# A change to a kernel

A Trainium2 kernel in Tile for eight cores. Each change is traced through the code before it is run; then its result is given, and at the end why.

## The inputs

From the reference program:

~~~python
kernel_name = 'mk_conv_seq_d4_conv_nchw256_d85dd5'
~~~

The reference program's inputs, by name, type and shape, before any split over the cores:

~~~text
x: bfloat16 [1, 256, 64, 64]
L0_conv_Wf: bfloat16 [256, 256]
L0_conv_Wg: bfloat16 [256, 256]
L0_conv_Wh: bfloat16 [256, 256]
L0_conv_Wv: bfloat16 [256, 256]
L0_conv_Wm: bfloat16 [256, 256]
L1_conv_wq: bfloat16 [32, 256]
L1_conv_bq: bfloat16 [32]
L1_conv_wk: bfloat16 [32, 256]
L1_conv_bk: bfloat16 [32]
L1_conv_wv: bfloat16 [256, 256]
L1_conv_bv: bfloat16 [256]
L1_conv_gamma: bfloat16 [1]
L2_conv_Wq: bfloat16 [256, 256]
L2_conv_bq: bfloat16 [256]
L2_conv_Wk: bfloat16 [256, 256]
L2_conv_bk: bfloat16 [256]
L2_conv_Wv: bfloat16 [256, 256]
L2_conv_bv: bfloat16 [256]
L2_conv_Wo: bfloat16 [256, 256]
L2_conv_bo: bfloat16 [256]
L3_conv_g_w: bfloat16 [128, 256]
L3_conv_g_b: bfloat16 [128]
L3_conv_theta_w: bfloat16 [128, 256]
L3_conv_theta_b: bfloat16 [128]
L3_conv_phi_w: bfloat16 [128, 256]
L3_conv_phi_b: bfloat16 [128]
L3_conv_W_w: bfloat16 [256, 128]
L3_conv_W_b: bfloat16 [256]
~~~

## The kernel

This version passes the check below.

~~~python
import concourse.bass as bass
from concourse import mybir
from concourse.kernels.custom_comms.mesh import tile_mesh_allgather_device, tile_mesh_alltoall_device
from concourse.masks import make_identity
AF = mybir.ActivationFunctionType
ALU = mybir.AluOpType
BF = mybir.dt.bfloat16
F32 = mybir.dt.float32
RG = [list(range(8))]
BANK = 2048
KEYS = [0, 1, 2, 3]
def input_shard_spec():
    return {}
class Acc:
    def __init__(self, total, make):
        self.tile = None
        self.total = total
        self.done = 0
        self.make = make
        self.group = None
def when_done(accs, fn):
    g = [len(accs), fn]
    for a in accs:
        a.group = g
def mix(a, b):
    t = [((i + 0.5) / len(a), 0, x) for i, x in enumerate(a)] + [((i + 0.5) / len(b), 1, x) for i, x in enumerate(b)]
    return [x for _, _, x in sorted(t, key=lambda y: y[:2])]
class Kern:
    def __init__(self, tc, ins, outs):
        self.tc, self.nc, self.ins, self.out = tc, tc.nc, ins, outs[0]
        self.queue = []
        self.pending = []
        self.par = 0
        self.posts = []
        self.fill = []
        self.sbanks = ((0, 3), (3, 3))
        self.n = 0
        self.kv = {}
    def name(self, s):
        self.n += 1
        return f"{s}{self.n}"
    def ps(self, bank, shape, dt=F32, nm="m"):
        return self.psum.tile(shape, dt, name=self.name(nm), offset=bank * BANK)
    def sb(self, shape, dt, nm):
        return self.const.tile(shape, dt, name=nm)
    def tmp(self, shape, dt, tag, bufs=2):
        return self.work.tile(shape, dt, name=self.name(tag), tag=tag, bufs=bufs)
    def unit(self, banks):
        nc = self.nc
        S = self.ps(self.sbanks[self.par][0], [128, len(banks) * 512], nm="S")
        self.par ^= 1
        runs = []
        for b, bank in enumerate(banks):
            i = 0
            while i < len(bank):
                j = i + 1
                while j < len(bank) and bank[j]["id"] == bank[i]["id"] and bank[j]["qc"] == bank[j - 1]["qc"] + 128:
                    j += 1
                runs.append((i, b, (j - i) * 128, bank[i]))
                i = j
        for i, b, n, pc in sorted(runs, key=lambda r: (r[0], r[1])):
            o = b * 512 + i * 128
            nc.tensor.matmul(S[:, o : o + n], pc["k"], pc["q"](pc["qc"], n), start=True, stop=True)
        used = sum(len(b) for b in banks) * 128
        P = self.tmp([128, 1536], BF, "P", 4)
        bias = banks[0][0].get("bias")
        if bias is None:
            nc.scalar.activation(P[:, :used], S[:, :used], AF.Exp)
        else:
            nc.scalar.activation(P[:, :used], S[:, :used], AF.Exp, bias=bias)
        self.pending.append([
            (P[:, b * 512 + i * 128 : b * 512 + i * 128 + 128], pc["pv"]) for b, bank in enumerate(banks) for i, pc in enumerate(bank)
        ])
        if len(self.pending) > 2:
            self.pv()
        if self.posts:
            self.posts[0][0] -= 1
            if self.posts[0][0] <= 0:
                self.posts.pop(0)[1]()
        elif self.fill:
            self.fill.pop(0)()
    def pv(self):
        for lhsT, (acc, (lo, hi), rhs) in self.pending.pop(0):
            if acc.tile is None:
                acc.tile = acc.make()
            acc.done += 1
            self.nc.tensor.matmul(acc.tile[:, lo:hi], lhsT, rhs, start=acc.done == 1, stop=acc.done == acc.total)
            if acc.done == acc.total and acc.group:
                acc.group[0] -= 1
                if acc.group[0] == 0:
                    acc.group[1]()
    def emit(self):
        n = self.sbanks[self.par][1]
        k = 1
        while k < min(n, len(self.queue)) and self.queue[k][0].get("bias") is self.queue[0][0].get("bias"):
            k += 1
        u, self.queue = self.queue[:k], self.queue[k:]
        self.unit(u)
    def attend(self, banks):
        self.queue += banks
        while len(self.queue) >= self.sbanks[self.par][1]:
            self.emit()
    def finish(self, accs):
        while any(a.done < a.total for a in accs):
            if self.queue:
                self.emit()
            else:
                self.pv()
    def step(self):
        if self.posts:
            self.posts.pop(0)[1]()
        elif self.queue:
            self.emit()
        else:
            self.pv()
    def need(self, layer, keys):
        for p in keys:
            while (layer, p) not in self.kv:
                self.step()
    def evac_T(self, srcs, dst, bank, rows=128, eng=None):
        nc = self.nc
        pt = self.ps(bank, [128, len(srcs), rows], BF, "pt")
        for i, s in enumerate(srcs):
            nc.tensor.transpose(pt[:, i, :], s, self.ident[:rows, :rows])
        if eng is nc.scalar:
            nc.scalar.copy(dst, pt[:])
        else:
            nc.vector.tensor_copy(dst, pt[:])
    def load_w(self, key, nm, eng=None):
        o, c = self.ins[key].shape
        P = min(o, 128)
        t = self.sb([P, max(1, o // 128), c], BF, nm + "_n")
        (eng or self.nc.sync).dma_start(t[:], self.ins[key][:, :].rearrange("(k p) c -> p k c", p=P))
        return t
    def wT(self, nat, nm, bank, eng=None):
        P, ko, c = nat.shape
        t = self.sb([128, c // 128, ko * P], BF, nm + "T")
        srcs = [nat[:, k, kc * 128 : (kc + 1) * 128] for kc in range(c // 128) for k in range(ko)]
        self.evac_T(srcs, t[:].rearrange("p a (k o) -> p (a k) o", k=ko), bank, P, eng)
        return t
    def col(self, key, nm, rep=1):
        nc = self.nc
        n = self.ins[key].shape[0]
        p = min(n, 128)
        raw = self.sb([p * rep, max(1, n // 128)], BF, nm + "_r")
        for r in range(rep):
            nc.sync.dma_start(raw[r * p : (r + 1) * p, :], self.ins[key][:].rearrange("(k p) -> p k", p=p))
        f = self.sb([p * rep, max(1, n // 128)], F32, nm)
        nc.vector.tensor_copy(f[:], raw[:])
        return f, raw
    def run(self):
        tc = self.tc
        with tc.sbuf_pool(name="const", bufs=1) as self.const, tc.sbuf_pool(name="work", bufs=2) as self.work, tc.psum_pool(
            name="ps", bufs=1
        ) as self.psum:
            with tc.manual_schedule(engines={mybir.EngineType.PE, mybir.EngineType.Activation}):
                self.body()
    def body(self):
        nc, ins = self.nc, self.ins
        sb = self.sb
        Wf = self.load_w("L0_conv_Wf", "Wf", nc.scalar)
        Wg = self.load_w("L0_conv_Wg", "Wg", nc.scalar)
        pid = nc.sync.partition_id()
        xf = ins["x"][0].rearrange("c h w -> c (h w)")
        xs = sb([128, 2, 16, 32], BF, "xs")
        for kc in range(2):
            v = xf[kc * 128 : (kc + 1) * 128, :].rearrange("c (nb n) -> c nb n", n=256)
            nc.sync.dma_start(xs[:, kc], v[:, :, bass.ds(pid * 32, 32)])
        Wh = self.load_w("L0_conv_Wh", "Wh")
        xo = sb([128, 2, 4, 128], BF, "xo")
        for kc in range(2):
            v = xf[kc * 128 : (kc + 1) * 128, :].rearrange("c (p m) -> c p m", p=4)
            nc.sync.dma_start(xo[:, kc], v[:, :, bass.ds(pid * 128, 128)])
        xo = xo[:].rearrange("c k p m -> c k (p m)")
        warm = sb([128, 512], BF, "warm")
        nc.vector.memset(warm[:].bitcast(F32), 0.0)
        self.ident = sb([128, 128], BF, "ident")
        make_identity(nc, self.ident[:])
        KZ = sb([128, 16, 256], BF, "KZ")
        QT = sb([128, 4, 8, 8, 16], BF, "QT")
        kzf = KZ[:].rearrange("p a b -> p (a b)").bitcast(F32)
        qzf = QT[:].rearrange("d p r o n -> d (p r o n)").bitcast(F32)
        nc.vector.memset(kzf[:, 0:512], 0.0)
        nc.vector.memset(qzf[:, 0:512], 0.0)
        nc.vector.memset(kzf[:, 512:2048], 0.0)
        nc.gpsimd.memset(qzf[:, 512:2048], 0.0)
        V0 = sb([128, 2, 16, 33], BF, "V0")
        nc.gpsimd.memset(V0[:, :, :, 32:33], 1.0)
        s0 = 32.0 ** -0.5
        def spin(n):
            pw = self.ps(5, [128, 512])
            for i in range(n):
                nc.tensor.matmul(pw[:], warm[:, 0:128], warm[:], start=True, stop=True)
        spin(4)
        WfT = self.wT(Wf, "Wf", 0, nc.scalar)
        WgT = self.wT(Wg, "Wg", 1)
        spin(5)
        def qproj(p, hf, bank, split=False):
            pq = self.ps(bank, [32, 16, 32])
            for nb in range(16):
                for kc in range(2):
                    o = p * 64 + hf * 32
                    nc.tensor.matmul(pq[:, nb], xs[:, kc, nb], WfT[:, kc, o : o + 32], start=kc == 0, stop=kc == 1)
            dst = QT[0:32, p, hf * 4 : hf * 4 + 4].rearrange("d r o n -> d (r o) n")
            src = pq[:].rearrange("d n x -> d x n")
            if split:
                nc.scalar.activation(dst[:, 0:16], src[:, 0:16], AF.Copy, scale=s0)
                nc.vector.tensor_scalar(dst[:, 16:32], src[:, 16:32], s0, None, ALU.mult)
            else:
                nc.vector.tensor_scalar(dst, src, s0, None, ALU.mult)
        def kproj(i, bank, split=False):
            pk = self.ps(bank, [32, 2, 256])
            for j in range(2):
                for kc in range(2):
                    nc.tensor.matmul(pk[:, j], xs[:, kc, 2 * i + j], WgT[:, kc, :], start=kc == 0, stop=kc == 1)
            dst = KZ[0:32, 2 * i : 2 * i + 2, :]
            if split:
                nc.scalar.copy(dst[:, 0], pk[:, 0])
                nc.vector.tensor_copy(dst[:, 1], pk[:, 1])
            else:
                nc.vector.tensor_copy(dst, pk[:])
        W = {}
        def vprep():
            W["h"] = self.wT(Wh, "Wh", 6)
        def vproj(oc, bank):
            pv = self.ps(bank, [128, 16, 32])
            for kc in range(2):
                nc.tensor.matmul(
                    pv[:].rearrange("o a b -> o (a b)"),
                    W["h"][:, kc, oc * 128 : (oc + 1) * 128],
                    xs[:, kc].rearrange("c a b -> c (a b)"),
                    start=kc == 0, stop=kc == 1,
                )
            nc.vector.tensor_copy(V0[:, oc, :, 0:32], pv[:])
        qproj(0, 0, 6, True)
        kproj(0, 7, True)
        vprep()
        def pre1():
            kproj(1, 7)
            vproj(0, 6)
        def pre2():
            kproj(2, 7)
            vproj(1, 6)
        stats = sb([128, 56], F32, "stats")
        wnat = {}
        for key, nm in (
            ("L0_conv_Wv", "Wv0"), ("L0_conv_Wm", "Wm0"), ("L1_conv_wq", "wq1"), ("L1_conv_wk", "wk1"), ("L1_conv_wv", "wv1"),
        ):
            wnat[nm] = self.load_w(key, nm)
        W["bk1"], _ = self.col("L1_conv_bk", "bk1", 4)
        bv1, _ = self.col("L1_conv_bv", "bv1")
        gr = sb([128, 1], BF, "gam_r")
        nc.sync.dma_start(gr[:], ins["L1_conv_gamma"][:].unsqueeze(0).broadcast_to([128, 1]))
        for key, nm in (
            ("L2_conv_Wq", "q2"), ("L2_conv_Wk", "k2"), ("L2_conv_Wv", "v2"), ("L2_conv_Wo", "o2"),
            ("L3_conv_theta_w", "t3"), ("L3_conv_phi_w", "p3"), ("L3_conv_g_w", "g3"), ("L3_conv_W_w", "w3"),
        ):
            wnat[nm] = self.load_w(key, nm)
        def prep_out0a():
            W["v0"] = self.wT(wnat["Wv0"], "Wv0", 7)
        def prep_out0b():
            t = sb([128, 2, 256], BF, "WvmT")
            pw = self.ps(7, [128, 2, 256])
            for hd in range(2):
                for m in range(2):
                    nc.tensor.matmul(pw[:, hd], wnat["Wm0"][:, m, hd * 128 : (hd + 1) * 128], W["v0"][:, m, :], start=m == 0, stop=m == 1)
            nc.vector.tensor_copy(t[:], pw[:])
            W["vm"] = t
        def rep4(nm, out):
            def f():
                t = self.wT(wnat[nm], nm, 7)
                r = sb([128, 2, 4, 32], BF, nm + "r")
                for i in range(4):
                    nc.vector.tensor_copy(r[:, :, i, :], t[:])
                W[out] = r
            return f
        def prep1b():
            gm = sb([128, 1], F32, "gam")
            nc.vector.tensor_copy(gm[:], gr[:])
            gbv = sb([128, 2], F32, "gbv")
            nc.vector.tensor_scalar(gbv[:], bv1[:], gm[:, 0:1], None, ALU.mult)
            W["gam"], W["gbv"] = gm, gbv
        def prepw(nm, out=None):
            def f():
                W[out or nm] = self.wT(wnat[nm], nm, 7)
            return f
        def bias_through(nm, wT, b, braw, n):
            pb = self.ps(7, [128, 2])
            for ch in range(2):
                for kc in range(n):
                    nc.tensor.matmul(pb[:, ch : ch + 1], wT[:, kc, ch * 128 : (ch + 1) * 128], braw[:, kc : kc + 1], start=kc == 0, stop=kc == n - 1)
            t = sb([128, 2], F32, nm)
            nc.vector.tensor_tensor(t[:], pb[:], b[:], ALU.add)
            return t
        def prep2():
            W["bq2"], _ = self.col("L2_conv_bq", "bq2")
            _, bvr = self.col("L2_conv_bv", "bv2")
            bo, _ = self.col("L2_conv_bo", "bo2")
            W["bo2"] = bias_through("bo2p", W["o2"], bo, bvr, 2)
        def prep3():
            W["bt3"], _ = self.col("L3_conv_theta_b", "bt3")
            _, bgr = self.col("L3_conv_g_b", "bg3")
            bw, _ = self.col("L3_conv_W_b", "bw3")
            W["bo3"] = bias_through("bo3p", W["w3"], bw, bgr, 1)
        self.fill = [pre1, pre2] + [lambda i=i: kproj(i, 7) for i in range(3, 8)] + [
            lambda: qproj(0, 1, 7),
            prep_out0a, prep_out0b, prep1b, rep4("wq1", "q1"), rep4("wk1", "k1"), prepw("wv1", "v1"),
            lambda: qproj(1, 0, 7), lambda: qproj(1, 1, 7),
            prepw("q2"), prepw("k2"), prepw("v2"),
            lambda: qproj(2, 0, 7), lambda: qproj(2, 1, 7),
            prepw("o2"), prep2, prepw("t3"), prepw("p3"), prepw("g3"), prepw("w3"), prep3,
            lambda: qproj(3, 0, 7), lambda: qproj(3, 1, 7),
        ]
        fills = {1: 16, 2: 21, 3: 30}
        nfill = len(self.fill)
        X = {i: sb([128, 2, 512], F32, f"X{i}") for i in (1, 2, 3)}
        XB = {i: sb([128, 2, 512], BF, f"XB{i}") for i in (1, 2, 3)}
        q1 = sb([128, 512], BF, "q1t")
        q2 = sb([128, 2, 512], BF, "q2t")
        q3 = sb([128, 512], BF, "q3t")
        kv = self.kv
        sh3 = sb([128, 1], F32, "sh3")
        nc.gpsimd.memset(sh3[:], -24.0)
        def gather(key, blocks, src, w):
            n = len(blocks)
            dst = sb([128, 8, n, w], BF, self.name("kv"))
            tile_mesh_allgather_device(
                self.tc, dst[:].rearrange("p r n w -> p r (n w)"), src[:].rearrange("p n w -> p (n w)"),
                "R p f -> S p R f", replica_groups=RG,
            )
            for i, p in enumerate(blocks):
                kv[key, p] = dst[:, :, i, :]
        def rng(blocks):
            return slice(blocks[0] * 128, blocks[-1] * 128 + 128)
        def proj1(p):
            xb, sl = XB[1], rng([p])
            src = sb([128, 1, 386], BF, f"kvs1_{p}")
            nc.gpsimd.memset(src[:, :, 384:386], 1.0)
            pp = self.ps(7, [128, 384])
            for kc in range(2):
                nc.tensor.matmul(pp[:, 0:128], W["q1"][:, kc].rearrange("c a b -> c (a b)"), xb[:, kc, sl], start=kc == 0, stop=kc == 1)
            for kc in range(2):
                nc.tensor.matmul(pp[:, 128:384], xb[:, kc, sl], W["v1"][:, kc, :], start=kc == 0, stop=kc == 1)
            nc.vector.tensor_copy(src[:, 0, 0:384], pp[:])
            gather(1, [p], src, 386)
        def projq1(p):
            sl = rng([p])
            pp = self.ps(7, [128, 128])
            for kc in range(2):
                nc.tensor.matmul(pp[:], W["k1"][:, kc].rearrange("c a b -> c (a b)"), XB[1][:, kc, sl], start=kc == 0, stop=kc == 1)
            nc.vector.tensor_scalar(q1[:, sl], pp[:], W["bk1"][:, 0:1], None, ALU.add)
            for ch in range(2):
                nc.vector.tensor_scalar(X[1][:, ch, sl], X[1][:, ch, sl], W["gbv"][:, ch : ch + 1], None, ALU.add)
        def proj2(p):
            sl, xb = rng([p]), XB[2]
            src = sb([128, 516], BF, self.name("kvs2_"))
            vv = src[:, 256:516].rearrange("p (h e) -> p h e", e=65)
            nc.gpsimd.memset(vv[:, :, 64:65], 1.0)
            pp = self.ps(7, [128, 512])
            for hp in range(2):
                for kc in range(2):
                    nc.tensor.matmul(pp[:, hp * 128 : hp * 128 + 128], W["k2"][:, kc, hp * 128 : hp * 128 + 128], xb[:, kc, sl], start=kc == 0, stop=kc == 1)
            for kc in range(2):
                nc.tensor.matmul(pp[:, 256:512], xb[:, kc, sl], W["v2"][:, kc, :], start=kc == 0, stop=kc == 1)
            nc.vector.tensor_copy(src[:, 0:256], pp[:, 0:256])
            nc.vector.tensor_copy(vv[:, :, 0:64], pp[:, 256:512].rearrange("p (h e) -> p h e", e=64))
            dst = sb([128, 8, 516], BF, f"kv2_{p}")
            tile_mesh_allgather_device(self.tc, dst[:], src[:], "R p f -> S p R f", replica_groups=RG)
            kv[2, p] = dst
        def projq2(blocks):
            nb, sl, xb = len(blocks), rng(blocks), XB[2]
            pp = self.ps(7, [128, 2, nb * 128])
            for ch in range(2):
                for kc in range(2):
                    nc.tensor.matmul(pp[:, ch], W["q2"][:, kc, ch * 128 : ch * 128 + 128], xb[:, kc, sl], start=kc == 0, stop=kc == 1)
            for ch in range(2):
                nc.vector.tensor_scalar(q2[:, ch, sl], pp[:, ch], W["bq2"][:, ch : ch + 1], 0.125, ALU.add, ALU.mult)
            for ch in range(2):
                nc.vector.tensor_scalar(X[2][:, ch, sl], X[2][:, ch, sl], W["bo2"][:, ch : ch + 1], None, ALU.add)
        def proj3(blocks):
            nb, sl, xb = len(blocks), rng(blocks), XB[3]
            src = sb([128, nb, 258], BF, self.name("kvs3_"))
            nc.gpsimd.memset(src[:, :, 256:258], 1.0)
            pp = self.ps(7, [128, 2, nb, 128])
            for kc in range(2):
                nc.tensor.matmul(pp[:, 0].rearrange("p n t -> p (n t)"), W["p3"][:, kc, :], xb[:, kc, sl], start=kc == 0, stop=kc == 1)
            for i, p in enumerate(blocks):
                for kc in range(2):
                    nc.tensor.matmul(pp[:, 1, i], xb[:, kc, rng([p])], W["g3"][:, kc, :], start=kc == 0, stop=kc == 1)
            nc.vector.tensor_copy(src[:, :, 0:256].rearrange("p n (a t) -> p a n t", a=2), pp[:])
            gather(3, blocks, src, 258)
        def projq3(blocks):
            nb, sl, xb = len(blocks), rng(blocks), XB[3]
            pp = self.ps(7, [128, nb * 128])
            for kc in range(2):
                nc.tensor.matmul(pp[:], W["t3"][:, kc, :], xb[:, kc, sl], start=kc == 0, stop=kc == 1)
            nc.vector.tensor_scalar(q3[:, sl], pp[:], W["bt3"][:, 0:1], None, ALU.add)
            for ch in range(2):
                nc.vector.tensor_scalar(X[3][:, ch, sl], X[3][:, ch, sl], W["bo3"][:, ch : ch + 1], None, ALU.add)
        def l0_banks(p, abank):
            acc = Acc(256, lambda: self.ps(abank, [128, 8 * 33], nm="acc"))
            banks = []
            for half in range(2):
                for nb in range(16):
                    for oc in range(2):
                        bank = []
                        for b in range(4):
                            r = half * 4 + b
                            bank.append(dict(
                                id=(nb, oc), k=KZ[:, nb, oc * 128 : oc * 128 + 128],
                                q=lambda c, n: QT[:, p].rearrange("d r o n -> d (r o n)")[:, c : c + n], qc=r * 128,
                                pv=(acc, (r * 33, r * 33 + 33), V0[:, oc, nb, :]),
                            ))
                        banks.append(bank)
            return acc, banks
        def l0_post(p, acc):
            sl = rng([p])
            zo = sb([128, 8, 32], BF, f"zo{p}")
            zT = sb([128, 2, 128], BF, f"zT{p}")
            def s0():
                av = acc.tile[:].rearrange("q (r e) -> q r e", e=33)
                st = stats[:, p * 8 : p * 8 + 8]
                nc.vector.tensor_copy(st, av[:, :, 32])
                rc = self.tmp([128, 8], F32, "rc")
                nc.vector.reciprocal(rc[:], st)
                z = sb([128, 8, 32], BF, f"z{p}")
                nc.vector.tensor_tensor(z[:], av[:, :, 0:32], rc[:].unsqueeze(2).broadcast_to([128, 8, 32]), ALU.mult)
                tile_mesh_alltoall_device(self.tc, zo[:], z[:], replica_groups=RG)
            def s1():
                zf = zo[:].rearrange("q r e -> q (r e)")
                self.evac_T([zf[:, 0:128], zf[:, 128:256]], zT[:], 7)
            def s2():
                pp = self.ps(7, [128, 2, 128])
                for ch in range(2):
                    for kc in range(2):
                        nc.tensor.matmul(pp[:, ch], W["vm"][:, kc, ch * 128 : ch * 128 + 128], zT[:, kc, :], start=kc == 0, stop=kc == 1)
                nc.vector.tensor_tensor(XB[1][:, :, sl], pp[:], xo[:, :, sl], ALU.add)
                nc.vector.tensor_tensor(X[1][:, :, sl], pp[:], xo[:, :, sl], ALU.add)
            s0()
            self.posts += [[3, s1], [1, s2], [1, lambda: proj1(p)], [1, lambda: projq1(p)]]
        def l1_acc(bank):
            return Acc(32, lambda: self.ps(bank, [128, 257], nm="acc"))
        def l1_banks(accs, keys):
            self.need(1, keys)
            pieces = [(p, r, qb) for p in keys for r in range(8) for qb in accs]
            banks = []
            for i in range(0, len(pieces), 4):
                j = len(banks) % 4
                bank = []
                for p, r, qb in pieces[i : i + 4]:
                    t = kv[1, p][:, r]
                    bank.append(dict(
                        id=(p, r), k=t[32 * j : 32 * j + 32, 0:128],
                        q=lambda c, n, j=j: q1[32 * j : 32 * j + 32, c : c + n], qc=qb * 128,
                        pv=(accs[qb], (0, 257), t[:, 128:385]),
                    ))
                banks.append(bank)
            return banks
        def l1_post(qb, acc):
            sl = rng([qb])
            on = sb([128, 256], BF, self.name("on1"))
            def s0():
                t = acc.tile
                st = stats[:, 32 + qb : 33 + qb]
                rc = self.tmp([128, 8], F32, "rc")
                nc.vector.tensor_copy(st, t[:, 256:257])
                nc.vector.reciprocal(rc[:, 0:1], st)
                nc.vector.tensor_scalar(on[:], t[:, 0:256], rc[:, 0:1], None, ALU.mult)
            def s1():
                pt = self.ps(7, [128, 2, 128], BF, "pt")
                for ch in range(2):
                    nc.tensor.transpose(pt[:, ch], on[:, ch * 128 : ch * 128 + 128], self.ident[:])
                nc.vector.scalar_tensor_tensor(XB[2][:, :, sl], pt[:], W["gam"][:, 0:1], X[1][:, :, sl], ALU.mult, ALU.add)
                nc.vector.scalar_tensor_tensor(X[2][:, :, sl], pt[:], W["gam"][:, 0:1], X[1][:, :, sl], ALU.mult, ALU.add)
            s0()
            self.posts += [[1, s1], [1, lambda: proj2(qb)], [1, lambda: projq2([qb])]]
        def l2_acc(bank):
            return Acc(128, lambda: self.ps(bank, [128, 260], nm="acc"))
        def l2_banks(acc, qb, keys):
            self.need(2, keys)
            banks = []
            for p in keys:
                for hp in range(2):
                    for g in range(2):
                        for hh in range(2):
                            bank = []
                            for r in range(g * 4, g * 4 + 4):
                                t = kv[2, p][:, r]
                                h = hp * 2 + hh
                                bank.append(dict(
                                    id=(hh, p, r), k=t[64 * hh : 64 * hh + 64, hp * 128 : hp * 128 + 128],
                                    q=lambda c, n, hh=hh, hp=hp: q2[64 * hh : 64 * hh + 64, hp, c : c + n], qc=qb * 128,
                                    pv=(acc, (h * 65, h * 65 + 65), t[:, 256 + h * 65 : 321 + h * 65]),
                                ))
                            banks.append(bank)
            return banks
        def l2_post(acc, qb):
            sl = rng([qb])
            on = sb([128, 4, 64], BF, f"on2_{qb}")
            oT = sb([128, 2, 128], BF, f"oT{qb}")
            def s0():
                av = acc.tile[:].rearrange("q (h e) -> q h e", e=65)
                st = stats[:, 36 + qb * 4 : 40 + qb * 4]
                nc.vector.tensor_copy(st, av[:, :, 64])
                rc = self.tmp([128, 8], F32, "rc")
                nc.vector.reciprocal(rc[:, 0:4], st)
                nc.vector.tensor_tensor(on[:], av[:, :, 0:64], rc[:, 0:4].unsqueeze(2).broadcast_to([128, 4, 64]), ALU.mult)
            def s1():
                of = on[:].rearrange("q h e -> q (h e)")
                self.evac_T([of[:, 0:128], of[:, 128:256]], oT[:], 7)
            def s2():
                pp = self.ps(7, [128, 2, 128])
                for ch in range(2):
                    for kc in range(2):
                        nc.tensor.matmul(pp[:, ch], W["o2"][:, kc, ch * 128 : ch * 128 + 128], oT[:, kc, :], start=kc == 0, stop=kc == 1)
                nc.vector.tensor_tensor(XB[3][:, :, sl], pp[:], X[2][:, :, sl], ALU.add)
                nc.vector.tensor_tensor(X[3][:, :, sl], pp[:], X[2][:, :, sl], ALU.add)
            s0()
            self.posts += [[1, s1], [1, s2], [1, lambda: proj3([qb])], [1, lambda: projq3([qb])]]
        def l3_acc(bank, nb):
            return Acc(nb * 32, lambda: self.ps(bank, [128, nb * 129], nm="acc"))
        def l3_banks(acc, blocks, keys):
            self.need(3, keys)
            pieces = []
            for p in keys:
                for r in range(8):
                    t = kv[3, p][:, r]
                    for i, qb in enumerate(blocks):
                        pieces.append(dict(
                            id=(p, r), k=t[:, 0:128], q=lambda c, m: q3[:, c : c + m], qc=qb * 128,
                            bias=sh3[:, 0:1], pv=(acc, (i * 129, i * 129 + 129), t[:, 128:257]),
                        ))
            return [pieces[i : i + 4] for i in range(0, len(pieces), 4)]
        def l3_post(acc, blocks):
            nb, sl = len(blocks), rng(blocks)
            n = nb * 128
            on = sb([128, nb, 128], BF, self.name("on3"))
            yT = sb([128, nb, 128], BF, self.name("yT"))
            def s0():
                av = acc.tile[:].rearrange("q (i e) -> q i e", e=129)
                st = stats[:, 52 + blocks[0] : 52 + blocks[0] + nb]
                nc.vector.tensor_copy(st, av[:, :, 128])
                rc = self.tmp([128, 8], F32, "rc")
                nc.vector.reciprocal(rc[:, 0:nb], st)
                nc.vector.tensor_tensor(on[:], av[:, :, 0:128], rc[:, 0:nb].unsqueeze(2).broadcast_to([128, nb, 128]), ALU.mult)
            def s1():
                self.evac_T([on[:, i] for i in range(nb)], yT[:], 7)
            def s2():
                pp = self.ps(7, [128, 2, n])
                for ch in range(2):
                    nc.tensor.matmul(pp[:, ch], W["w3"][:, 0, ch * 128 : ch * 128 + 128], yT[:].rearrange("p i t -> p (i t)"), start=True, stop=True)
                of = self.out[0].rearrange("c h w -> c (h w)")
                for ch in range(2):
                    for i, p in enumerate(blocks):
                        xc = sb([128, 128], BF, self.name("xc"))
                        nc.vector.tensor_tensor(xc[:], pp[:, ch, i * 128 : i * 128 + 128], X[3][:, ch, rng([p])], ALU.add)
                        xg = sb([128, 8, 128], BF, self.name("xg"))
                        tile_mesh_allgather_device(self.tc, xg[:], xc[:], "R p f -> S p R f", replica_groups=RG)
                        nc.sync.dma_start(of[ch * 128 : ch * 128 + 128, p * 1024 : p * 1024 + 1024], xg[:].rearrange("p r f -> p (r f)"))
            s0()
            self.posts += [[1, s1], [1, s2]]
        L0 = {}
        for p in range(3):
            acc, banks = l0_banks(p, 6)
            when_done([acc], lambda p=p, acc=acc: l0_post(p, acc))
            self.attend(banks)
            while nfill - len(self.fill) < fills[p + 1]:
                self.fill.pop(0)()
        while self.queue:
            self.emit()
        self.sbanks = ((0, 2), (2, 2))
        acc, banks = l0_banks(3, 4)
        when_done([acc], lambda acc=acc: l0_post(3, acc))
        a = {0: l1_acc(5), 1: l1_acc(6), 2: l1_acc(4), 3: l1_acc(5)}
        for qb in range(4):
            when_done([a[qb]], lambda qb=qb: l1_post(qb, a[qb]))
        pick = lambda *q: {i: a[i] for i in q}
        self.attend(banks[:16])
        b01 = l1_banks(pick(0, 1), [0, 1])
        self.attend(mix(banks[16:], b01[:4]))
        self.finish([acc])
        self.attend(b01[4:])
        self.attend(l1_banks(pick(0, 1), [2]))
        self.attend(l1_banks(pick(2), [0, 1, 2]))
        for qb in range(3):
            self.attend(l1_banks(pick(qb), [3]))
        self.attend(l1_banks(pick(3), KEYS))
        c = {0: l2_acc(6), 1: l2_acc(5), 2: l2_acc(6), 3: l2_acc(5)}
        for qb in range(4):
            when_done([c[qb]], lambda qb=qb: l2_post(c[qb], qb))
        self.finish([a[3]])
        while self.queue:
            self.emit()
        self.sbanks = ((0, 3), (3, 2))
        self.par = 0
        for keys in ([0], [1], [2]):
            self.attend(l2_banks(c[0], 0, keys))
        self.attend(l2_banks(c[1], 1, [0, 1, 2]))
        self.attend(l2_banks(c[0], 0, [3]))
        self.attend(l2_banks(c[1], 1, [3]))
        self.attend(l2_banks(c[2], 2, KEYS))
        c01, c2, c3 = l3_acc(6, 2), l3_acc(5, 1), l3_acc(6, 1)
        for acc, bl in ((c01, [0, 1]), (c2, [2]), (c3, [3])):
            when_done([acc], lambda acc=acc, bl=bl: l3_post(acc, bl))
        last = l2_banks(c[3], 3, KEYS)
        self.attend(last[:8])
        self.attend(mix(last[8:], l3_banks(c01, [0, 1], [0, 1])))
        self.finish([c[3]])
        self.attend(l3_banks(c01, [0, 1], [2]))
        self.attend(l3_banks(c2, [2], [0, 1, 2]))
        self.attend(l3_banks(c01, [0, 1], [3]))
        self.attend(l3_banks(c2, [2], [3]))
        self.attend(l3_banks(c3, [3], KEYS))
        self.finish([c3])
        while self.posts:
            self.step()
def kernel(tc, ins, outs):
    Kern(tc, ins, outs).run()
~~~

## The check

Each version is built for the chip and then run in the instruction-level simulator with its race detector on. The run must end, and the outputs must be finite and agree with the reference within bounds. A version can fail by a data race, a semaphore race, a deadlock, NaN or inf, wrong values, a read of memory that it has not written, or a refusal by the build. The simulator fills memory that was never written with NaN and refuses most reads of bytes that still belong to an earlier tile. Tile gives a tile its slot at its first write; tiles of one tag take their slots in the order in which the code first writes them, while other ready work may be reordered; a deadlock over slots is found when the kernel is built.

## Change 1, to the kernel above

~~~diff
--- before.py
+++ after.py
@@ -36,6 +36,8 @@
         self.sbanks = ((0, 3), (3, 3))
         self.n = 0
         self.kv = {}
+        self.lag = 3
+        self.misc = 7
     def name(self, s):
         self.n += 1
         return f"{s}{self.n}"
@@ -62,7 +64,7 @@
             o = b * 512 + i * 128
             nc.tensor.matmul(S[:, o : o + n], pc["k"], pc["q"](pc["qc"], n), start=True, stop=True)
         used = sum(len(b) for b in banks) * 128
-        P = self.tmp([128, 1536], BF, "P", 4)
+        P = self.tmp([128, 1536], BF, "P", 5)
         bias = banks[0][0].get("bias")
         if bias is None:
             nc.scalar.activation(P[:, :used], S[:, :used], AF.Exp)
@@ -71,7 +73,7 @@
         self.pending.append([
             (P[:, b * 512 + i * 128 : b * 512 + i * 128 + 128], pc["pv"]) for b, bank in enumerate(banks) for i, pc in enumerate(bank)
         ])
-        if len(self.pending) > 2:
+        if len(self.pending) > self.lag:
             self.pv()
         if self.posts:
             self.posts[0][0] -= 1
@@ -145,15 +147,17 @@
         raw = self.sb([p * rep, max(1, n // 128)], BF, nm + "_r")
         for r in range(rep):
             nc.sync.dma_start(raw[r * p : (r + 1) * p, :], self.ins[key][:].rearrange("(k p) -> p k", p=p))
-        f = self.sb([p * rep, max(1, n // 128)], F32, nm)
-        nc.vector.tensor_copy(f[:], raw[:])
-        return f, raw
+        def f32():
+            f = self.sb([p * rep, max(1, n // 128)], F32, nm)
+            nc.vector.tensor_copy(f[:], raw[:])
+            return f
+        return raw, f32
     def run(self):
         tc = self.tc
         with tc.sbuf_pool(name="const", bufs=1) as self.const, tc.sbuf_pool(name="work", bufs=2) as self.work, tc.psum_pool(
             name="ps", bufs=1
         ) as self.psum:
-            with tc.manual_schedule(engines={mybir.EngineType.PE, mybir.EngineType.Activation}):
+            with tc.manual_schedule(engines={mybir.EngineType.PE, mybir.EngineType.Activation, mybir.EngineType.DVE}):
                 self.body()
     def body(self):
         nc, ins = self.nc, self.ins
@@ -195,33 +199,39 @@
         WfT = self.wT(Wf, "Wf", 0, nc.scalar)
         WgT = self.wT(Wg, "Wg", 1)
         spin(5)
-        def qproj(p, hf, bank, split=False):
-            pq = self.ps(bank, [32, 16, 32])
-            for nb in range(16):
+        def qproj(p, bank=None):
+            pq = self.ps(bank or self.misc, [128, 4, 64])
+            for g in range(4):
                 for kc in range(2):
-                    o = p * 64 + hf * 32
-                    nc.tensor.matmul(pq[:, nb], xs[:, kc, nb], WfT[:, kc, o : o + 32], start=kc == 0, stop=kc == 1)
-            dst = QT[0:32, p, hf * 4 : hf * 4 + 4].rearrange("d r o n -> d (r o) n")
-            src = pq[:].rearrange("d n x -> d x n")
-            if split:
-                nc.scalar.activation(dst[:, 0:16], src[:, 0:16], AF.Copy, scale=s0)
-                nc.vector.tensor_scalar(dst[:, 16:32], src[:, 16:32], s0, None, ALU.mult)
+                    nc.tensor.matmul(pq[:, g], xs[:, kc, 4 * g : 4 * g + 4, :], WfT[:, kc, p * 64 : p * 64 + 64], start=kc == 0, stop=kc == 1)
+            return pq
+        def qevac(p, pq, j, hf, eng):
+            dst = QT[0:32, p].rearrange("d r o (g j) -> d j (r o) g", j=4)[:, j]
+            src = pq[32 * j : 32 * j + 32].rearrange("d g x -> d x g")
+            if hf is not None:
+                dst, src = dst[:, hf * 32 : hf * 32 + 32], src[:, hf * 32 : hf * 32 + 32]
+            if eng is nc.scalar:
+                nc.scalar.activation(dst, src, AF.Copy, scale=s0)
             else:
                 nc.vector.tensor_scalar(dst, src, s0, None, ALU.mult)
-        def kproj(i, bank, split=False):
-            pk = self.ps(bank, [32, 2, 256])
-            for j in range(2):
-                for kc in range(2):
-                    nc.tensor.matmul(pk[:, j], xs[:, kc, 2 * i + j], WgT[:, kc, :], start=kc == 0, stop=kc == 1)
-            dst = KZ[0:32, 2 * i : 2 * i + 2, :]
-            if split:
-                nc.scalar.copy(dst[:, 0], pk[:, 0])
-                nc.vector.tensor_copy(dst[:, 1], pk[:, 1])
+        def qfull(p):
+            pq = qproj(p)
+            for j in range(4):
+                qevac(p, pq, j, None, nc.vector)
+        def kproj(g, bank=None):
+            pk = self.ps(bank or self.misc, [128, 256])
+            for kc in range(2):
+                nc.tensor.matmul(pk[:], xs[:, kc, 4 * g : 4 * g + 4, :], WgT[:, kc, :], start=kc == 0, stop=kc == 1)
+            return pk
+        def kevac(g, pk, j, eng):
+            dst, src = KZ[0:32, 4 * g + j, :], pk[32 * j : 32 * j + 32, :]
+            if eng is nc.scalar:
+                nc.scalar.copy(dst, src)
             else:
-                nc.vector.tensor_copy(dst, pk[:])
+                nc.vector.tensor_copy(dst, src)
         W = {}
         def vprep():
-            W["h"] = self.wT(Wh, "Wh", 6)
+            W["h"] = self.wT(Wh, "Wh", 7)
         def vproj(oc, bank):
             pv = self.ps(bank, [128, 16, 32])
             for kc in range(2):
@@ -232,23 +242,34 @@
                     start=kc == 0, stop=kc == 1,
                 )
             nc.vector.tensor_copy(V0[:, oc, :, 0:32], pv[:])
-        qproj(0, 0, 6, True)
-        kproj(0, 7, True)
-        vprep()
+        pq = qproj(0, 6)
+        pk = kproj(0, 7)
+        for j in range(4):
+            qevac(0, pq, j, 0, nc.scalar if j < 2 else nc.vector)
+        kevac(0, pk, 0, nc.scalar)
+        kevac(0, pk, 1, nc.vector)
+        def pre0():
+            kevac(0, pk, 2, nc.vector)
+            kevac(0, pk, 3, nc.vector)
+            vprep()
+            for j in range(4):
+                qevac(0, pq, j, 1, nc.vector)
         def pre1():
-            kproj(1, 7)
-            vproj(0, 6)
-        def pre2():
-            kproj(2, 7)
-            vproj(1, 6)
+            vproj(0, 7)
+            vproj(1, 7)
+            self.lag = 2
+        def kmore(g):
+            pk = kproj(g, 7)
+            for j in range(4):
+                kevac(g, pk, j, nc.vector)
         stats = sb([128, 56], F32, "stats")
         wnat = {}
         for key, nm in (
             ("L0_conv_Wv", "Wv0"), ("L0_conv_Wm", "Wm0"), ("L1_conv_wq", "wq1"), ("L1_conv_wk", "wk1"), ("L1_conv_wv", "wv1"),
         ):
             wnat[nm] = self.load_w(key, nm)
-        W["bk1"], _ = self.col("L1_conv_bk", "bk1", 4)
-        bv1, _ = self.col("L1_conv_bv", "bv1")
+        bk1 = self.col("L1_conv_bk", "bk1", 4)
+        bv1 = self.col("L1_conv_bv", "bv1")
         gr = sb([128, 1], BF, "gam_r")
         nc.sync.dma_start(gr[:], ins["L1_conv_gamma"][:].unsqueeze(0).broadcast_to([128, 1]))
         for key, nm in (
@@ -257,10 +278,10 @@
         ):
             wnat[nm] = self.load_w(key, nm)
         def prep_out0a():
-            W["v0"] = self.wT(wnat["Wv0"], "Wv0", 7)
+            W["v0"] = self.wT(wnat["Wv0"], "Wv0", self.misc)
         def prep_out0b():
             t = sb([128, 2, 256], BF, "WvmT")
-            pw = self.ps(7, [128, 2, 256])
+            pw = self.ps(self.misc, [128, 2, 256])
             for hd in range(2):
                 for m in range(2):
                     nc.tensor.matmul(pw[:, hd], wnat["Wm0"][:, m, hd * 128 : (hd + 1) * 128], W["v0"][:, m, :], start=m == 0, stop=m == 1)
@@ -268,24 +289,28 @@
             W["vm"] = t
         def rep4(nm, out):
             def f():
-                t = self.wT(wnat[nm], nm, 7)
+                t = self.wT(wnat[nm], nm, self.misc)
                 r = sb([128, 2, 4, 32], BF, nm + "r")
                 for i in range(4):
                     nc.vector.tensor_copy(r[:, :, i, :], t[:])
                 W[out] = r
             return f
+        cols = {k: self.col(*a) for k, a in dict(
+            bq2=("L2_conv_bq", "bq2"), bv2=("L2_conv_bv", "bv2"), bo2=("L2_conv_bo", "bo2"),
+            bt3=("L3_conv_theta_b", "bt3"), bg3=("L3_conv_g_b", "bg3"), bw3=("L3_conv_W_b", "bw3"),
+        ).items()}
         def prep1b():
             gm = sb([128, 1], F32, "gam")
             nc.vector.tensor_copy(gm[:], gr[:])
             gbv = sb([128, 2], F32, "gbv")
-            nc.vector.tensor_scalar(gbv[:], bv1[:], gm[:, 0:1], None, ALU.mult)
-            W["gam"], W["gbv"] = gm, gbv
+            nc.vector.tensor_scalar(gbv[:], bv1[0][:], gm[:, 0:1], None, ALU.mult)
+            W["gam"], W["gbv"], W["bk1"] = gm, gbv, bk1[1]()
         def prepw(nm, out=None):
             def f():
-                W[out or nm] = self.wT(wnat[nm], nm, 7)
+                W[out or nm] = self.wT(wnat[nm], nm, self.misc)
             return f
         def bias_through(nm, wT, b, braw, n):
-            pb = self.ps(7, [128, 2])
+            pb = self.ps(self.misc, [128, 2])
             for ch in range(2):
                 for kc in range(n):
                     nc.tensor.matmul(pb[:, ch : ch + 1], wT[:, kc, ch * 128 : (ch + 1) * 128], braw[:, kc : kc + 1], start=kc == 0, stop=kc == n - 1)
@@ -293,25 +318,18 @@
             nc.vector.tensor_tensor(t[:], pb[:], b[:], ALU.add)
             return t
         def prep2():
-            W["bq2"], _ = self.col("L2_conv_bq", "bq2")
-            _, bvr = self.col("L2_conv_bv", "bv2")
-            bo, _ = self.col("L2_conv_bo", "bo2")
-            W["bo2"] = bias_through("bo2p", W["o2"], bo, bvr, 2)
+            W["bq2"] = cols["bq2"][1]()
+            W["bo2"] = bias_through("bo2p", W["o2"], cols["bo2"][1](), cols["bv2"][0], 2)
         def prep3():
-            W["bt3"], _ = self.col("L3_conv_theta_b", "bt3")
-            _, bgr = self.col("L3_conv_g_b", "bg3")
-            bw, _ = self.col("L3_conv_W_b", "bw3")
-            W["bo3"] = bias_through("bo3p", W["w3"], bw, bgr, 1)
-        self.fill = [pre1, pre2] + [lambda i=i: kproj(i, 7) for i in range(3, 8)] + [
-            lambda: qproj(0, 1, 7),
-            prep_out0a, prep_out0b, prep1b, rep4("wq1", "q1"), rep4("wk1", "k1"), prepw("wv1", "v1"),
-            lambda: qproj(1, 0, 7), lambda: qproj(1, 1, 7),
-            prepw("q2"), prepw("k2"), prepw("v2"),
-            lambda: qproj(2, 0, 7), lambda: qproj(2, 1, 7),
-            prepw("o2"), prep2, prepw("t3"), prepw("p3"), prepw("g3"), prepw("w3"), prep3,
-            lambda: qproj(3, 0, 7), lambda: qproj(3, 1, 7),
+            W["bt3"] = cols["bt3"][1]()
+            W["bo3"] = bias_through("bo3p", W["w3"], cols["bw3"][1](), cols["bg3"][0], 1)
+        self.fill = [
+            pre0, lambda: kmore(1), pre1, lambda: kmore(2), lambda: None, lambda: None, lambda: kmore(3), lambda: None,
+            prep_out0a, prep_out0b, prep1b, rep4("wq1", "q1"), rep4("wk1", "k1"), prepw("wv1", "v1"), lambda: qfull(1),
+            prepw("q2"), prepw("k2"), prepw("v2"), lambda: qfull(2),
+            prepw("o2"), prep2, prepw("t3"), prepw("p3"), prepw("g3"), prepw("w3"), prep3, lambda: qfull(3),
         ]
-        fills = {1: 16, 2: 21, 3: 30}
+        fills = {1: 15, 2: 19, 3: 27}
         nfill = len(self.fill)
         X = {i: sb([128, 2, 512], F32, f"X{i}") for i in (1, 2, 3)}
         XB = {i: sb([128, 2, 512], BF, f"XB{i}") for i in (1, 2, 3)}
@@ -336,7 +354,7 @@
             xb, sl = XB[1], rng([p])
             src = sb([128, 1, 386], BF, f"kvs1_{p}")
             nc.gpsimd.memset(src[:, :, 384:386], 1.0)
-            pp = self.ps(7, [128, 384])
+            pp = self.ps(self.misc, [128, 384])
             for kc in range(2):
                 nc.tensor.matmul(pp[:, 0:128], W["q1"][:, kc].rearrange("c a b -> c (a b)"), xb[:, kc, sl], start=kc == 0, stop=kc == 1)
             for kc in range(2):
@@ -345,7 +363,7 @@
             gather(1, [p], src, 386)
         def projq1(p):
             sl = rng([p])
-            pp = self.ps(7, [128, 128])
+            pp = self.ps(self.misc, [128, 128])
             for kc in range(2):
                 nc.tensor.matmul(pp[:], W["k1"][:, kc].rearrange("c a b -> c (a b)"), XB[1][:, kc, sl], start=kc == 0, stop=kc == 1)
             nc.vector.tensor_scalar(q1[:, sl], pp[:], W["bk1"][:, 0:1], None, ALU.add)
@@ -356,7 +374,7 @@
             src = sb([128, 516], BF, self.name("kvs2_"))
             vv = src[:, 256:516].rearrange("p (h e) -> p h e", e=65)
             nc.gpsimd.memset(vv[:, :, 64:65], 1.0)
-            pp = self.ps(7, [128, 512])
+            pp = self.ps(self.misc, [128, 512])
             for hp in range(2):
                 for kc in range(2):
                     nc.tensor.matmul(pp[:, hp * 128 : hp * 128 + 128], W["k2"][:, kc, hp * 128 : hp * 128 + 128], xb[:, kc, sl], start=kc == 0, stop=kc == 1)
@@ -369,7 +387,7 @@
             kv[2, p] = dst
         def projq2(blocks):
             nb, sl, xb = len(blocks), rng(blocks), XB[2]
-            pp = self.ps(7, [128, 2, nb * 128])
+            pp = self.ps(self.misc, [128, 2, nb * 128])
             for ch in range(2):
                 for kc in range(2):
                     nc.tensor.matmul(pp[:, ch], W["q2"][:, kc, ch * 128 : ch * 128 + 128], xb[:, kc, sl], start=kc == 0, stop=kc == 1)
@@ -381,7 +399,7 @@
             nb, sl, xb = len(blocks), rng(blocks), XB[3]
             src = sb([128, nb, 258], BF, self.name("kvs3_"))
             nc.gpsimd.memset(src[:, :, 256:258], 1.0)
-            pp = self.ps(7, [128, 2, nb, 128])
+            pp = self.ps(self.misc, [128, 2, nb, 128])
             for kc in range(2):
                 nc.tensor.matmul(pp[:, 0].rearrange("p n t -> p (n t)"), W["p3"][:, kc, :], xb[:, kc, sl], start=kc == 0, stop=kc == 1)
             for i, p in enumerate(blocks):
@@ -391,14 +409,18 @@
             gather(3, blocks, src, 258)
         def projq3(blocks):
             nb, sl, xb = len(blocks), rng(blocks), XB[3]
-            pp = self.ps(7, [128, nb * 128])
+            pp = self.ps(self.misc, [128, nb * 128])
             for kc in range(2):
                 nc.tensor.matmul(pp[:], W["t3"][:, kc, :], xb[:, kc, sl], start=kc == 0, stop=kc == 1)
             nc.vector.tensor_scalar(q3[:, sl], pp[:], W["bt3"][:, 0:1], None, ALU.add)
             for ch in range(2):
                 nc.vector.tensor_scalar(X[3][:, ch, sl], X[3][:, ch, sl], W["bo3"][:, ch : ch + 1], None, ALU.add)
         def l0_banks(p, abank):
-            acc = Acc(256, lambda: self.ps(abank, [128, 8 * 33], nm="acc"))
+            def make():
+                if p < 3:
+                    self.misc = 13 - abank
+                return self.ps(abank, [128, 8 * 33], nm="acc")
+            acc = Acc(256, make)
             banks = []
             for half in range(2):
                 for nb in range(16):
@@ -420,17 +442,17 @@
             def s0():
                 av = acc.tile[:].rearrange("q (r e) -> q r e", e=33)
                 st = stats[:, p * 8 : p * 8 + 8]
-                nc.vector.tensor_copy(st, av[:, :, 32])
                 rc = self.tmp([128, 8], F32, "rc")
-                nc.vector.reciprocal(rc[:], st)
+                nc.vector.reciprocal(rc[:], av[:, :, 32])
                 z = sb([128, 8, 32], BF, f"z{p}")
                 nc.vector.tensor_tensor(z[:], av[:, :, 0:32], rc[:].unsqueeze(2).broadcast_to([128, 8, 32]), ALU.mult)
+                nc.vector.tensor_copy(st, rc[:])
                 tile_mesh_alltoall_device(self.tc, zo[:], z[:], replica_groups=RG)
             def s1():
                 zf = zo[:].rearrange("q r e -> q (r e)")
-                self.evac_T([zf[:, 0:128], zf[:, 128:256]], zT[:], 7)
+                self.evac_T([zf[:, 0:128], zf[:, 128:256]], zT[:], self.misc)
             def s2():
-                pp = self.ps(7, [128, 2, 128])
+                pp = self.ps(self.misc, [128, 2, 128])
                 for ch in range(2):
                     for kc in range(2):
                         nc.tensor.matmul(pp[:, ch], W["vm"][:, kc, ch * 128 : ch * 128 + 128], zT[:, kc, :], start=kc == 0, stop=kc == 1)
@@ -463,11 +485,11 @@
                 t = acc.tile
                 st = stats[:, 32 + qb : 33 + qb]
                 rc = self.tmp([128, 8], F32, "rc")
-                nc.vector.tensor_copy(st, t[:, 256:257])
-                nc.vector.reciprocal(rc[:, 0:1], st)
+                nc.vector.reciprocal(rc[:, 0:1], t[:, 256:257])
                 nc.vector.tensor_scalar(on[:], t[:, 0:256], rc[:, 0:1], None, ALU.mult)
+                nc.vector.tensor_copy(st, rc[:, 0:1])
             def s1():
-                pt = self.ps(7, [128, 2, 128], BF, "pt")
+                pt = self.ps(self.misc, [128, 2, 128], BF, "pt")
                 for ch in range(2):
                     nc.tensor.transpose(pt[:, ch], on[:, ch * 128 : ch * 128 + 128], self.ident[:])
                 nc.vector.scalar_tensor_tensor(XB[2][:, :, sl], pt[:], W["gam"][:, 0:1], X[1][:, :, sl], ALU.mult, ALU.add)
@@ -501,15 +523,15 @@
             def s0():
                 av = acc.tile[:].rearrange("q (h e) -> q h e", e=65)
                 st = stats[:, 36 + qb * 4 : 40 + qb * 4]
-                nc.vector.tensor_copy(st, av[:, :, 64])
                 rc = self.tmp([128, 8], F32, "rc")
-                nc.vector.reciprocal(rc[:, 0:4], st)
+                nc.vector.reciprocal(rc[:, 0:4], av[:, :, 64])
                 nc.vector.tensor_tensor(on[:], av[:, :, 0:64], rc[:, 0:4].unsqueeze(2).broadcast_to([128, 4, 64]), ALU.mult)
+                nc.vector.tensor_copy(st, rc[:, 0:4])
             def s1():
                 of = on[:].rearrange("q h e -> q (h e)")
-                self.evac_T([of[:, 0:128], of[:, 128:256]], oT[:], 7)
+                self.evac_T([of[:, 0:128], of[:, 128:256]], oT[:], self.misc)
             def s2():
-                pp = self.ps(7, [128, 2, 128])
+                pp = self.ps(self.misc, [128, 2, 128])
                 for ch in range(2):
                     for kc in range(2):
                         nc.tensor.matmul(pp[:, ch], W["o2"][:, kc, ch * 128 : ch * 128 + 128], oT[:, kc, :], start=kc == 0, stop=kc == 1)
@@ -539,29 +561,35 @@
             def s0():
                 av = acc.tile[:].rearrange("q (i e) -> q i e", e=129)
                 st = stats[:, 52 + blocks[0] : 52 + blocks[0] + nb]
-                nc.vector.tensor_copy(st, av[:, :, 128])
                 rc = self.tmp([128, 8], F32, "rc")
-                nc.vector.reciprocal(rc[:, 0:nb], st)
+                nc.vector.reciprocal(rc[:, 0:nb], av[:, :, 128])
                 nc.vector.tensor_tensor(on[:], av[:, :, 0:128], rc[:, 0:nb].unsqueeze(2).broadcast_to([128, nb, 128]), ALU.mult)
+                nc.vector.tensor_copy(st, rc[:, 0:nb])
             def s1():
-                self.evac_T([on[:, i] for i in range(nb)], yT[:], 7)
+                self.evac_T([on[:, i] for i in range(nb)], yT[:], self.misc)
             def s2():
-                pp = self.ps(7, [128, 2, n])
+                pp = self.ps(self.misc, [128, 2, n])
                 for ch in range(2):
                     nc.tensor.matmul(pp[:, ch], W["w3"][:, 0, ch * 128 : ch * 128 + 128], yT[:].rearrange("p i t -> p (i t)"), start=True, stop=True)
                 of = self.out[0].rearrange("c h w -> c (h w)")
-                for ch in range(2):
-                    for i, p in enumerate(blocks):
+                parts = []
+                for i, p in enumerate(blocks):
+                    for ch in range(2):
                         xc = sb([128, 128], BF, self.name("xc"))
                         nc.vector.tensor_tensor(xc[:], pp[:, ch, i * 128 : i * 128 + 128], X[3][:, ch, rng([p])], ALU.add)
-                        xg = sb([128, 8, 128], BF, self.name("xg"))
-                        tile_mesh_allgather_device(self.tc, xg[:], xc[:], "R p f -> S p R f", replica_groups=RG)
-                        nc.sync.dma_start(of[ch * 128 : ch * 128 + 128, p * 1024 : p * 1024 + 1024], xg[:].rearrange("p r f -> p (r f)"))
+                        parts.append((sb([128, 8, 128], BF, self.name("xg")), xc, ch, p))
+                with self.tc.collective(replica_groups=RG, shared_outs=[g[:] for g, _, _, _ in parts], sems=len(parts)) as cc:
+                    for sem, (g, xc, _, _) in zip(cc.sems, parts):
+                        cc.remote_dma_broadcast_einops(g[:], xc[:], remote_sem=sem, repeat="R p f -> S p R f")
+                    for sem, (g, xc, ch, p) in zip(cc.sems, parts):
+                        cc.wait_inc(sem, 16, acquire=[g[:]])
+                for g, _, ch, p in parts:
+                    nc.sync.dma_start(of[ch * 128 : ch * 128 + 128, p * 1024 : p * 1024 + 1024], g[:].rearrange("p r f -> p (r f)"))
             s0()
             self.posts += [[1, s1], [1, s2]]
         L0 = {}
         for p in range(3):
-            acc, banks = l0_banks(p, 6)
+            acc, banks = l0_banks(p, (6, 7, 6)[p])
             when_done([acc], lambda p=p, acc=acc: l0_post(p, acc))
             self.attend(banks)
             while nfill - len(self.fill) < fills[p + 1]:
~~~

### Trace

1. Hunks in order.
   - `__init__`: adds `lag = 3` and `misc = 7`.
   - `unit`: tag "P" goes from 4 to 5 slots, and the PV threshold becomes `self.lag`.
   - `col`: returns `(raw, f32)`, with the fp32 copy made on call.
   - `run`: adds DVE to the manual schedule.
   - `qproj`/`kproj`: 128-partition outputs in banks 6 and 7, with evacuation by 32-partition quarter. `vprep` moves to bank 7.
   - `pre0`, `pre1`, `kmore` and the fill list: 27 entries, `fills = {1: 15, 2: 19, 3: 27}`.
   - Bias columns are loaded early through `cols`.
   - Bank 7 becomes `self.misc`. The L0 accumulators use banks 6, 7, 6, then 4.
   - Each `s0` takes the reciprocal from PSUM, and `stats` receives the reciprocal.
   - `l3_post.s2`: one `tc.collective` with one semaphore per part replaces the separate allgathers.

2. P slots and lag. Units 0, 1 and 2 leave 1, 2 and 3 pending, none above 3. After unit 2 the third fill, `pre1`, sets `lag = 2`. Unit 3 makes 4 pending and pops one, so 3 remain. Every later unit also goes 4 to 3, so the depth stays at 3. When unit n writes P, units n-1, n-2 and n-3 are unread, which makes four live tiles. Five slots hold them, and the reuser of slot n-5 finds its PV matmuls already emitted.

3. Is V0 ready by the first PV? `pre1` emits both `vproj` calls before unit 3's `self.pv()`, and the ones column comes from `nc.gpsimd.memset(V0[:, :, :, 32:33], 1.0)`. Yes.

4. Q layout. `xs[:, kc, 4 * g : 4 * g + 4, :]` has 4 × 32 = 128 columns, so output row 32j+d belongs to nb = 4g+j. The output is `pq[:, g]`, [128, 64], and the tile is 4 × 64 × 4 = 1024 bytes, inside one bank. The destination splits n as `(g j)` with j=4, also n = 4g+j, and selects j, giving [32, 64, 4]. The source `d g x -> d x g` has the same shape. The first trip (g=0, j=0) fills n=0; the last (g=3, j=3) fills n=15. Half 0 covers x 0..31, which is r 0..3, exactly the `qc` of L0's first half. The layout agrees.

5. Accumulation bits. Each g runs kc=0 with start and kc=1 without, closing before the next g. A later start clears the bank's bits but not its data, as the Trainium skill's PSUM page says, and no closed group is added to again.

6. Is the 3-D stationary operand legal? Other calls flatten first, while this one passes four contiguous runs of 32, adjacent in memory, with 128 elements per partition. The body of `matmul` is not printed. The hardware pattern has step/count pairs for several dims, so nothing printed refuses it; a small uncertainty stays.

7. Quarter evacuations. Source partitions start at 32j and the destination at 0. Each instruction has a single tensor input, so the hazard of two SBUF inputs in different quadrants does not arise. ACT and DVE both read bank 6, and Tile orders two engines in one bank. Outputs go to bf16 SBUF, not PSUM.

8. K timing.
   - Unit 0 uses nb 0, 0, 1: `kevac` j=0 and 1 precede it. `pre0` follows with nb 2 and 3.
   - Unit 1 uses 1, 2, 2. Then `kmore(1)` gives 4..7.
   - Unit 2 uses 3, 3, 4.
   - Unit 3 uses 4, 5, 5, and its fill `kmore(2)` gives 8..11.
   - Unit 5 uses 7, 8, 8.
   - Unit 6 uses 9, 9, 10, and its fill `kmore(3)` gives 12..15.
   - Unit 8 is the first to use nb 12.

   Every block exists before its read. Half 1 of Q comes in `pre0`, long before bank index 32.

9. Banks 6 and 7 at the start. `pk` lives in bank 7 until `kevac(0, pk, 3)`, which `pre0` emits before `vprep()`. `pq` lives in bank 6 until `pre0`'s last `qevac`, and accumulator 0 is created only at unit 3. No tile is read after its successor begins.

10. Accumulator rotation. L0 block 0 has 64 banks: 21 units and one left over. Unit 21 holds that one and two of block 1. Its `pv` finishes accumulator 0, so `l0_post(0)` emits `s0` reading bank 6; only then does `make` put accumulator 1 in bank 7 with `misc = 6`. Block 1 leaves two, so the same happens in unit 42 with 7 and 6 swapped. Fills and posts evacuate their own misc tile before returning, so no misc tile spans the change. Block 3 has `p < 3` false, and misc stays 7 beside accumulators in 4, 5 and 6.

11. Does the deeper pending list disturb the later bank changes? `finish([a[3]])` ends every L1 accumulator before S may use bank 4. The accumulators follow queue order, which depth does not alter.

12. Fill order. `qfull(1)` is entry 15, `qfull(2)` entry 19 and `qfull(3)` entry 27, matching `fills`. `prep_out0b` sets `W["vm"]` and `prep1b` sets `W["bk1"]` within the first 15, before any L0 post.

13. DVE in program order. PE, ACT and DVE now follow the same emission order. Each wait found above points to an earlier emission, so their orders alone form no cycle. Moving `col`'s copies into the preps puts them behind earlier DVE work. `bv1[0][:]` is bf16 [128,2], with an fp32 `gm` scalar and an fp32 output: legal. `bias_through` still gets an fp32 `b` and a bf16 `braw`.

14. Reciprocals. `rc` is fp32 and the PSUM read is a single input. `stats` has no reader in the printed code, so its altered content reaches no output.

15. Final gather. For blocks [0,1] there are four parts, each with its own `xc`, `g` and semaphore; the other calls have two. All `xc` writes precede the broadcasts. Each `wait_inc(sem, 16, acquire=[g[:]])` precedes the output DMA of that `g`. The part order and indices `ch`, `p` are the same on every core. How a broadcast from eight cores adds up to 16 is not printed; the per-part semaphores keep one part's arrivals from meeting another's wait.

16. Space. P grows by 3072 bytes per partition. The large tiles (the gathers about 74 KiB, X/XB 18, KZ/QT 16, P 15, `xg` 16, weights) come to well under 208 KiB.

17. Weighing. No printed line gives a fault. The riskiest new access is the accumulator moving between banks 6 and 7 under a changing `misc`; it is closed because `acc.group[1]()` emits `s0` before the next `acc.make()`. Unseen are the collective's count of 16 and the 3-D stationary operand. The forecast is that the version passes.

Verdict before the run: it passes the check (chance of passing: 82 in 100).

### Result

The version passed the check.

## Why change 1 passed

A near version deadlocked:

~~~text
concourse.bass_interp.DeadlockException: Deadlock detected!
Tile acc19_284 (needed by I-285, InstMatmult from kernel.py::89) is waiting for a slot of tag 'offset=12288 bytes=2048 bufs=1 align_bytes=32' of pool 'ps' (bufs=1); all of that tag's slots are held by m5_159.
If the tiles on a line above must be live at the same time, raise bufs= for their tag or give some of them another tag.
If tiles on the same bytes must be live at the same time, give one of them other bytes, for example with offset= or a larger ring window.
Core 0, ins I-286, InstMatmult from kernel.py::89 deadlocked waiting for instruction I-285, InstMatmult from kernel.py::89 to start in instruction I-286
[cut]
~~~

From that version to this one:

~~~diff
--- before.py
+++ after.py
@@ -253,5 +253,4 @@
             kevac(0, pk, 3, nc.vector)
             vprep()
-        def pre4():
             for j in range(4):
                 qevac(0, pq, j, 1, nc.vector)
@@ -326,5 +325,5 @@
             W["bo3"] = bias_through("bo3p", W["w3"], cols["bw3"][1](), cols["bg3"][0], 1)
         self.fill = [
-            pre0, lambda: kmore(1), pre1, lambda: kmore(2), pre4, lambda: None, lambda: kmore(3), lambda: None,
+            pre0, lambda: kmore(1), pre1, lambda: kmore(2), lambda: None, lambda: None, lambda: kmore(3), lambda: None,
             prep_out0a, prep_out0b, prep1b, rep4("wq1", "q1"), rep4("wk1", "k1"), prepw("wv1", "v1"), lambda: qfull(1),
             prepw("q2"), prepw("k2"), prepw("v2"), lambda: qfull(2),
~~~

The tightest place is bank 6 at the first PV. `pq = qproj(0, 6)` (counting `self.name` calls, `m5`) holds it until its last evacuation. Unit 3's `self.pv()` then creates the first accumulator there, since 6 * 2048 = 12288 is the message's offset. This version emits the half-1 loop `qevac(0, pq, j, 1, nc.vector)` inside `pre0`, the fill of unit 0, so every reader of `pq` precedes that matmul in emission order.

The near version put the loop in `pre4`, the fifth fill, run after unit 4. The message shows `acc19_284`, needed by I-285, waiting for the slot held by `m5_159`. The remaining leg is likely, since the text is cut: PE, held to program order, stops at I-285 with I-286 behind it. The matmuls of `kmore(2)`, unit 3's fill, come later still. DVE is in the manual schedule too, so `pre4`'s evacuations stand behind the `kevac` calls of `kmore(2)`, which need those matmuls.

The rule, from the code and the message: with PE and DVE both in program order, a bank's last DVE reader must not stand behind DVE work that needs a PE instruction emitted after the PE write that takes the bank over. Emitting the reader before that write ensures this.

The trace in hindsight. The forecast was right. Step 9 decided it: `pq` stays in bank 6 "until `pre0`'s last `qevac`, and accumulator 0 is created only at unit 3". Step 13 stated the ordering principle.

Step 16 has one false number: "the gathers about 74 KiB". They are 4 × (6176 + 8256 + 4128) = 74,240 bytes, which is 72.5 KiB; the space verdict is unaffected. Step 2 is false where it says that every later unit goes from 4 to 3 and the depth stays at 3: after block 3, `self.finish([acc])` calls `self.pv()` with an empty queue until nothing is pending, and with `lag = 2` the units that follow hold only 2. Four live P tiles remain the most there are, so five slots still suffice.

Steps 6 and 15 rested on unprinted code. The pass settles the 3-D stationary operand for the build and the simulator, not for the chip (not run). It also settles the count of 16: in a `repeat=` push each of 8 senders adds 2 to the receiver's semaphore. Step 17 named the later 6/7 rotation as riskiest; the near run shows the first takeover of bank 6 breaking when the evacuation came late.

To carry over. When an engine joins a manual schedule and a PSUM bank passes from one tile to another, list the emission order of the old tile's last reader and the new tile's first PE write. A reader that comes first is the safe order; one that comes later escapes this deadlock only if nothing ahead of it on its own engine needs a PE instruction emitted after that write.
